# A change to a kernel

A Trainium2 kernel in Tile for eight cores. Each change is traced through the code before it is run; then its result is given, and at the end why.

## The inputs

From the reference program:

~~~python
kernel_name = 'mk_adj_ffn_d2_adj_r2_845830'
~~~

The reference program's inputs, by name, type and shape, before any split over the cores:

~~~text
x: bfloat16 [2048, 256]
adj: bfloat16 [2048, 2048]
L0_gnn_Wgcn1: bfloat16 [256, 256]
L0_gnn_bgcn1: bfloat16 [256]
L0_gnn_Wgcn12: bfloat16 [256, 256]
L0_gnn_bgcn12: bfloat16 [256]
L0_ffn_Wg: bfloat16 [256, 16]
L0_ffn_bg: bfloat16 [16]
L0_ffn_W1: bfloat16 [16, 256, 1024]
L0_ffn_b1: bfloat16 [16, 1024]
L0_ffn_W2: bfloat16 [16, 1024, 256]
L0_ffn_b2: bfloat16 [16, 256]
L0_ffn_gamma: bfloat16 [256]
L0_ffn_beta: bfloat16 [256]
L1_gnn_W: bfloat16 [256, 256]
L1_ffn_Wg: bfloat16 [256, 8]
L1_ffn_W1: bfloat16 [8, 256, 1024]
L1_ffn_b1: bfloat16 [8, 1024]
L1_ffn_W2: bfloat16 [8, 1024, 256]
L1_ffn_b2: bfloat16 [8, 256]
~~~

## The kernel

This version passes the check below. Parts that the changes do not touch are left out, as marked.

~~~python
from concourse import bass, mybir
from concourse.masks import make_identity
BF = mybir.dt.bfloat16
F32 = mybir.dt.float32
I32 = mybir.dt.int32
A = mybir.AluOpType
AF = mybir.ActivationFunctionType
ET = mybir.EngineType
G = [list(range(8))]
CORES = ("core_a", "core_b", "hbm")
EPS = 1e-5
LOW, HIGH = -3.0e38, 3.0e38
LAYERS = {
# ... lines 14 to 22 left out
def kernel(tc, ins, outs):
# ... lines 24 to 30 left out
    ):
        def mm(shape, dt=F32):
            return pmm.tile(shape, dt, tag="mm", name="mm")
        def sb(shape, dt=F32, name=None):
            return cst.tile(shape, dt, name=name)
        x0 = sb([128, 2, 256], BF, "x0")
        nc.sync.dma_start(out=x0[:], in_=ins["x"].rearrange("(h p) d -> p h d", p=128))
        ad = [sb([128, 2, 512], BF, f"ad{c}") for c in range(4)]
        for c in range(4):
            nc.sync.dma_start(out=ad[c][:], in_=ins["adj"][:, c * 512:(c + 1) * 512].rearrange("(h p) j -> p h j", p=128))
        def wload(name):
            w = sb([128, 2, 256], BF, "w_" + name)
            nc.sync.dma_start(out=w[:], in_=ins[name].rearrange("(k p) d -> p k d", p=128))
            return w
        def bcast(name, n):
            t = sb([128, n], BF, "b_" + name)
            nc.sync.dma_start(out=t[:], in_=ins[name].rearrange("(o n) -> o n", o=1).broadcast_to([128, n]))
            return t
        wg1 = wload("L0_gnn_Wgcn1")
        gb1 = sb([1, 256], BF, "gb1")
        nc.sync.dma_start(out=gb1[:], in_=ins["L0_gnn_bgcn1"].rearrange("(o n) -> o n", o=1))
        wg2 = wload("L0_gnn_Wgcn12")
        gb2 = bcast("L0_gnn_bgcn12", 256)
        wgr = {}
        for L in LAYERS:
            E = LAYERS[L][0]
            wgr[L] = sb([128, 2, E], BF, "wg" + L)
# ... lines 58 to 61 left out
        for L, (E, el, _, _) in LAYERS.items():
            b1r[L] = sb([8 * el, 128], BF, "b1r" + L)
            for l in range(el):
                nc.sync.dma_start(out=b1r[L][8 * l:8 * l + 8, :],
                                  in_=ins[L + "_ffn_b1"][bass.ds(pid * el + l, 1), :].rearrange("e (m p) -> (e m) p", p=128))
            b2s[L] = sb([E, 256], BF, "b2" + L)
# ... lines 68 to 71 left out
        w1s = {L: sb([128, v[1], 2, 1024], BF, "w1" + L) for L, v in LAYERS.items()}
        w2s = {L: sb([128, v[1], 8, 256], BF, "w2" + L) for L, v in LAYERS.items()}
        def load_experts(L, after):
            el = LAYERS[L][1]
            w1, w2 = w1s[L], w2s[L]
            nc.gpsimd.tensor_copy(w1[0:1, 0, 0, 0:1], after[0:1, 0, 0:1])
            nc.sync.dma_start(out=w1[:], in_=ins[L + "_ffn_W1"][bass.ds(pid * el, el)].rearrange("e (k p) n -> p e k n", p=128))
            nc.sync.dma_start(out=w2[:], in_=ins[L + "_ffn_W2"][bass.ds(pid * el, el)].rearrange("e (m p) d -> p e m d", p=128))
        wz = sb([128, 512], BF, "wz")
        nc.vector.memset(wz[:], 1.0)
        ones = wz[:, :128]
        idb = sb([128, 128], BF, "idb")
        make_identity(nc, idb[:])
        mhalf = sb([128, 4], F32, "mhalf")
        nc.vector.memset(mhalf[:], -0.5)
        idf = sb([128, 128], F32, "idf")
        nc.vector.tensor_copy(idf[:], idb[:])
        cmean = sb([128, 128], F32, "cmean")
        nc.vector.memset(cmean[:], 1.0 / 256)
        tri = sb([128, 128], BF, "tri")
        nc.gpsimd.memset(tri[:], 1.0)
        nc.gpsimd.affine_select(out=tri[:], in_=tri[:], compare_op=A.is_ge, fill=0.0, base=0,
                                pattern=[[1, 128]], channel_multiplier=-1)
        lgs = {L: sb([128, 2, v[0] + 6], F32, "lg" + L) for L, v in LAYERS.items()}
        for L in LAYERS:
            nc.vector.memset(lgs[L][:], LOW)
        pw = pwm.tile([128, 512], F32, name="pw")
# ... lines 99 to 104 stand in the diff
            st = wk.tile([128, 2, 6], F32, name="st")
            mv = wk.tile([128, 2, 2], F32, name="mv" + tag)
            ve = wk.tile([128, 2], F32, name="ve")
            rs = wk.tile([128, 2], F32, name="rs" + tag)
            for h in range(2):
                nc.vector.bn_stats(st[:, h], srcs[h])
            for h in range(2):
                nc.vector.bn_aggr(mv[:, h], st[:, h])
            if epsv is None:
                nc.vector.tensor_scalar(ve[:], mv[:, :, 1], EPS, None, A.add)
            else:
                nc.vector.tensor_tensor(ve[:], mv[:, :, 1], epsv, A.add)
            rsq(rs[:], ve[:], 2)
# ... lines 118 to 124 stand in the diff
            pt = mm([128, 2, 256], BF)
            for kk in range(2):
                for h in range(2):
                    o = (g % 2) * 256 + kk * 128
                    nc.tensor.transpose(pt[:, kk, h * 128:(h + 1) * 128], ad[g // 2][:, h, o:o + 128], idb[:])
            if eng == "v":
                nc.vector.tensor_copy(AT[g][:], pt[:])
            else:
                nc.scalar.copy(AT[g][:], pt[:])
        def deg_group(g):
            for h in range(2):
                for kk in range(2):
                    nc.tensor.matmul(pd[:, h:h + 1], AT[g][:, kk, h * 128:(h + 1) * 128], ones[:, 0:1],
                                     start=g == 0 and kk == 0 and h == 0, stop=g == 7 and kk == 1, skip_group_check=True)
        mv, rs = stats([x0[:, 0], x0[:, 1]], None, "a")
        at_group(0, "s")
        at_group(1, "s")
# ... lines 142 to 176 stand in the diff
                                                       repeat="R p d -> S p R d") for h in range(2)]
                for h in range(2):
                    cc.wait_inc(cc.sems[h], incs[h], acquire=[sb_out[h][:]])
        def half_tiles(name, dt=F32):
            return [sb([128, 256], dt, f"{name}{h}") for h in range(2)]
        def ev_tiles(name):
            return [sb([128, 8, 256], BF, f"{name}{h}") for h in range(2)]
        wcs = {}
        for L in LAYERS:
# ... lines 186 to 240 stand in the diff
        load_experts("L0", ev1[1])
        ev2 = ev_tiles("ev2")
        send_ag("g2", h1, ev2)
        def rows_gate(L, pl, rows):
            pt = [mm([128, 2, 128]) for h in range(2)]
            rT = [wk.tile([128, 2, 128], F32, name=f"rT{h}") for h in range(2)]
            for h in range(2):
                for k in range(2):
                    nc.tensor.transpose(pt[h][:, k], rows[h][:, k * 128:(k + 1) * 128], idf[:])
            nc.scalar.copy(rT[0][:], pt[0][:])
            nc.vector.tensor_copy(rT[1][:], pt[1][:])
            for h in range(2):
                for k in range(2):
                    nc.tensor.matmul(pl[:, h], rT[h][:, k], wcs[L][:, k], start=h == 0 and k == 0, stop=False, skip_group_check=True)
        pz = [mm([128, 256]) for h in range(2)]
        pl = mm([128, 2, 16])
        for h in range(2):
            nc.tensor.matmul(pz[h][:], idf[:], xbs[h][:], start=True, stop=False, skip_group_check=True)
        pwc = mm([128, 2, 16])
        for k in range(2):
            for d in range(2):
                nc.tensor.matmul(pwc[:, k], w12T[:, d, k * 128:(k + 1) * 128], wcs["L0"][:, d], start=d == 0, stop=d == 1)
        rows_gate("L0", pl, xbs)
        wch = sb([128, 2, 16], BF, "wch")
        wcl = sb([128, 2, 16], BF, "wcl")
        nc.vector.tensor_copy(wch[:], pwc[:])
        nc.vector.tensor_tensor(wcl[:], pwc[:], wch[:], A.subtract)
        b1s = {}
        for L, (E, el, _, _) in LAYERS.items():
            pt = mm([128, 8 * el], BF)
            nc.tensor.transpose(pt[:], b1r[L][:], idb[:8 * el, :8 * el])
            b1s[L] = sb([128, 8 * el], F32, "b1" + L)
            nc.scalar.copy(b1s[L][:], pt[:])
        iot = {}
        for c0, cw in ((0, 80), (64, 64)):
            t = sb([128, cw, 8], BF, f"iota{c0}")
# ... lines 277 to 290 stand in the diff
                    for r in range(8):
                        nc.tensor.matmul(pa[dh][:], ev[p][:, r, dh * 128:(dh + 1) * 128], AT[r][:, p],
                                         start=p == 0 and r == 0 and own is None, stop=p == 1 and r == 7,
                                         skip_group_check=True)
            nc.scalar.copy(aT[0][:], pa[0][:])
            nc.vector.tensor_copy(aT[1][:], pa[1][:])
            return aT
        def select(L):
            E, el, units, cap = LAYERS[L]
            lg = lgs[L]
            m8 = wk.tile([128, 2, 8], F32, name="m8")
            mr = wk.tile([128, 2, E + 6], F32, name="mr" + L)
            mask = wk.tile([128, 2, E], BF, name="mask" + L)
            for h in range(2):
                nc.vector.max(m8[:, h], lg[:, h, :E])
            nc.vector.memset(m8[:, :, 2:8], LOW)
            for h in range(2):
                nc.vector.match_replace(mr[:, h], m8[:, h], lg[:, h], HIGH)
            nc.vector.tensor_tensor(mask[:], mr[:, :, :E], lg[:, :, :E], A.not_equal)
            pp = mm([128, 2, E])
# ... lines 311 to 320 stand in the diff
            for i, (l, c0, cw) in enumerate(units):
                Ps.append(wk.tile([128, 2, cw, 8], BF, name=f"P{i}", tag=f"P{i}", bufs=1))
                Xs.append(wk.tile([128, 8, 2, cw], BF, name=f"Xs{i}", tag=f"Xs{i}", bufs=1))
                Xr.append(sb([128, 8, 2, cw], BF, f"Xr{L}{i}"))
            with tc.collective(replica_groups=G, shared_outs=[t[:] for t in Xr], sems=nu) as cc:
# ... lines 326 to 333 stand in the diff
                    n = 0
                    for b in range(nb):
                        for k in range(2):
                            pxs = mm([128, cb, 8])
                            for h in range(2):
                                nc.tensor.matmul(pxs[:].rearrange("p c d -> p (c d)"), f[h][:, k * 128:(k + 1) * 128],
                                                 Ps[i][:, h, b * cb:(b + 1) * cb].rearrange("p c d -> p (c d)"),
                                                 start=h == 0, stop=h == 1)
                            src = pxs[:].rearrange("p c d -> p d c")
                            dst = Xs[i][:, :, k, b * cb:(b + 1) * cb]
                            if n == 3 or (i == 1 and n % 2 == 1):
                                nc.vector.tensor_copy(dst, src)
                            else:
                                nc.scalar.copy(dst, src)
                            n += 1
                    incs.append(cc.remote_dma_broadcast_einops(
                        Xr[i][:].rearrange("p r k c -> p r (k c)"), Xs[i][:].rearrange("p r k c -> p r (k c)"),
                        remote_sem=cc.sems[i], rearrange="R p S f -> S p R f"))
                for i in range(nu):
                    cc.wait_inc(cc.sems[i], incs[i], acquire=[Xr[i][:]])
            return Ps, Xr
        def gates(L, m8, mask, rs):
            E, el, units, cap = LAYERS[L]
            lg = lgs[L]
            nm = wk.tile([128, 2], F32, name="nm")
            ex = wk.tile([128, 2, E], F32, name="ex" + L)
            sm = wk.tile([128, 2], F32, name="sm")
            gt = wk.tile([128, 2, E], F32, name="gt" + L)
            if rs is None:
                nc.vector.tensor_scalar(nm[:], m8[:, :, 0], -1.0, None, A.mult)
            else:
                nc.vector.scalar_tensor_tensor(nm[:], m8[:, :, 0], -1.0, rs[:], A.mult, A.mult)
            for h in range(2):
                nc.scalar.activation(ex[:, h], lg[:, h, :E], AF.Exp, bias=nm[:, h:h + 1],
                                     scale=1.0 if rs is None else rs[:, h:h + 1], accum_out=sm[:, h:h + 1])
            rsm = wk.tile([128, 2], F32, name="rsm")
            nc.vector.reciprocal(rsm[:], sm[:])
            for h in range(2):
                nc.vector.scalar_tensor_tensor(gt[:, h], ex[:, h], rsm[:, h:h + 1], mask[:, h], A.mult, A.mult)
            gtb = wk.tile([128, 2, E], BF, name="gtb" + L)
            if L == "L1":
                dm = wk.tile([128, 1], F32, name="dm")
                nc.scalar.activation(dm[:], sm[:, 0:1], AF.Gelu)
                tv = wk.tile([128, 2], F32, name="tv")
                nc.vector.reduce_sum(tv[:], gt[:], axis=mybir.AxisListType.X)
                nc.vector.tensor_scalar(tv[:], tv[:], 1e-6, None, A.add)
                nc.vector.reciprocal(tv[:], tv[:])
                for h in range(2):
                    nc.vector.tensor_scalar(gtb[:, h], gt[:, h], tv[:, h:h + 1], None, A.mult)
            else:
                nc.vector.tensor_copy(gtb[:], gt[:])
            pgt = mm([E, 256], BF)
            for h in range(2):
                nc.tensor.transpose(pgt[:, h * 128:(h + 1) * 128], gtb[:, h], idb[:])
            gT = wk.tile([E, 256], BF, name="gT" + L)
            nc.scalar.copy(gT[:], pgt[:])
# ... lines 390 to 412 stand in the diff
                        for h in range(2):
                            nc.tensor.transpose(pt[:, k, h * 128:(h + 1) * 128], f[h][:, k * 128:(k + 1) * 128], idb[:])
                    nc.vector.tensor_copy(fT[:], pt[:])
                    br = ov.tile([8 * E, 128], BF, name="br", bufs=1)
                    nc.sync.dma_start(out=br[:], in_=ins[L + "_ffn_b1"].rearrange("e (m p) -> (e m) p", p=128))
                    pb = mm([128, 8 * E], BF)
                    nc.tensor.transpose(pb[:], br[:], idb[:8 * E, :8 * E])
                    ba = ov.tile([128, 8 * E], F32, name="ba", bufs=1)
                    nc.vector.tensor_copy(ba[:], pb[:])
                    for e in range(E):
                        we1 = ov.tile([128, 2, 1024], BF, name="we1")
                        we2 = ov.tile([128, 8, 256], BF, name="we2")
                        nc.sync.dma_start(out=we1[:], in_=ins[L + "_ffn_W1"][e].rearrange("(k p) n -> p k n", p=128))
                        nc.sync.dma_start(out=we2[:], in_=ins[L + "_ffn_W2"][e].rearrange("(m p) d -> p m d", p=128))
                        ht = ov.tile([128, 8, 256], BF, name="hto")
                        for m in range(8):
                            ps = mm([128, 256])
                            for k in range(2):
                                nc.tensor.matmul(ps[:], we1[:, k, m * 128:(m + 1) * 128], fT[:, k], start=k == 0, stop=k == 1)
                            nc.scalar.activation(ht[:, m], ps[:], act, bias=ba[:, e * 8 + m:e * 8 + m + 1])
                        for h in range(2):
                            py = mm([128, 256])
# ... lines 435 to 465 stand in the diff
                    for q in range(qn):
# ... lines 467 to 477 stand in the diff
                if i == nu - 1:
                    c = (nq + 1) // 2
                    pieces += [(i, 0, c), (i, c, nq)]
# ... lines 481 to 504 stand in the diff
                if j == len(pieces) - 1:
                    warm(2)
                for h in range(2):
                    for q in range(q0, q1):
# ... lines 509 to 515 stand in the diff
                                 skip_group_check=True)
        for dh in range(2):
            for h in range(2):
# ... lines 519 to 526 stand in the diff
        f0b = half_tiles("f0b", BF)
        m8, mask, pos, pp = select("L0")
        nc.vector.scalar_tensor_tensor(nmr[:], mv[:, :, 0], -1.0, rs[:], A.mult, A.mult)
# ... lines 530 to 549 stand in the diff
        vec = wk.tile([128, 2], F32, name="vec")
        st = wk.tile([128, 2, 6], F32, name="st")
        x2 = half_tiles("x2")
        x2t = half_tiles("x2t")
        h2 = half_tiles("h2", BF)
        def half_stats(src, mvx, vex, rsx, h):
            nc.vector.bn_stats(st[:, h], src)
# ... lines 557 to 564 stand in the diff
        rsd = wk.tile([128, 2], F32, name="rsd")
        ved = wk.tile([128, 2], F32, name="ved")
        st = wk.tile([128, 2, 6], F32, name="st")
# ... lines 568 to 573 stand in the diff
            nc.vector.tensor_tensor(sc[:, h:h + 1], rsd[:, h:h + 1], dis1[:, h:h + 1], A.mult)
            nc.vector.scalar_tensor_tensor(nb[:, h:h + 1], mvd[:, h, 0:1], -1.0, sc[:, h:h + 1], A.mult, A.mult)
            nc.scalar.activation(h2[h][:], x2[h][:], AF.Identity, scale=sc[:, h:h + 1], bias=nb[:, h:h + 1])
        ev3 = ev_tiles("ev3")
        send_ag("g3", h2, ev3)
        x2s = half_tiles("x2s")
        for h in range(2):
# ... lines 581 to 587 stand in the diff
            for j in range(2):
                nc.tensor.matmul(pzT[j][:], wgl[:, dh, j * 128:(j + 1) * 128], aT[dh][:], start=dh == 0, stop=dh == 1)
        for dh in range(2):
            for h in range(2):
                nc.tensor.matmul(pz[h][:], aT[dh][:, h * 128:(h + 1) * 128], wgl[:, dh], start=dh == 0, stop=dh == 1)
        rT = [wk.tile([128, 256], F32, name=f"rTz{j}") for j in range(2)]
        nc.scalar.activation(rT[0][:], pzT[0][:], AF.Relu)
        nc.vector.tensor_scalar(rT[1][:], pzT[1][:], 0.0, None, A.max)
        for j in range(2):
# ... lines 597 to 626 stand in the diff
        fin = ev_tiles("fin")
        send_ag("fin", x4, fin)
        for h in range(2):
            nc.sync.dma_start(out=outs[0].rearrange("(r h p) d -> h p r d", p=128, h=2)[h], in_=fin[h][:])
~~~

## The check

Each version is built for the chip and then run in the instruction-level simulator with its race detector on. The run must end, and the outputs must be finite and agree with the reference within bounds. A version can fail by a data race, a semaphore race, a deadlock, NaN or inf, wrong values, a read of memory that it has not written, or a refusal by the build. The simulator fills memory that was never written with NaN and refuses most reads of bytes that still belong to an earlier tile. Tile gives a tile its slot at its first write; tiles of one tag take their slots in the order in which the code first writes them, while other ready work may be reordered; a deadlock over slots is found when the kernel is built.

## Change 1, to the kernel above

~~~diff
--- before.py
+++ after.py
@@ -99,6 +99,9 @@
         def warm(n, cols=512):
             for _ in range(n):
                 nc.tensor.matmul(pw[:, :cols], ones, wz[:, :cols], start=True, stop=True)
+        def tick(col, n):
+            nc.tensor.matmul(pw[0:1, :16], col, idf[:, :16], start=True, stop=True)
+            warm(n)
         def rsq(out, in_, n):
             nc.gpsimd.tensor_tensor(out, in_, mhalf[:, :n], A.pow)
         def stats(srcs, epsv, tag):
@@ -118,7 +121,7 @@
             return mv, rs
         def norm(out, src, mv, rs, h):
             nc.vector.tensor_scalar(out, src, mv[:, h, 0:1], rs[:, h:h + 1], A.subtract, A.mult)
-        warm(8)
+        warm(6)
         AT = [sb([128, 2, 256], BF, f"AT{g}") for g in range(8)]
         pd = mm([128, 2])
         def at_group(g, eng):
@@ -142,35 +145,36 @@
         hx = sb([128, 2, 256], BF, "hx")
         for h in range(2):
             norm(hx[:, h], x0[:, h], mv, rs, h)
-        at_group(2, "s")
+        at_group(2, "v")
+        at_group(3, "s")
         phx = mm([128, 2, 256], BF)
         for k in range(2):
             for h in range(2):
                 nc.tensor.transpose(phx[:, k, h * 128:(h + 1) * 128], hx[:, h, k * 128:(k + 1) * 128], idb[:])
         hxT = sb([128, 2, 256], BF, "hxT")
         nc.vector.tensor_copy(hxT[:], phx[:])
+        at_group(4, "v")
         deg_group(0)
-        at_group(3, "s")
         deg_group(1)
-        at_group(4, "v")
+        at_group(5, "s")
         deg_group(2)
+        deg_group(3)
+        at_group(6, "v")
+        at_group(7, "v")
+        deg_group(4)
+        deg_group(5)
         pS = [mm([128, 256]) for h in range(2)]
         for h in range(2):
             for k in range(2):
                 nc.tensor.matmul(pS[h][:], hxT[:, k, h * 128:(h + 1) * 128], wg1[:, k], start=k == 0, stop=k == 1)
-        at_group(5, "s")
-        deg_group(3)
-        at_group(6, "v")
-        deg_group(4)
-        at_group(7, "s")
-        for g in (5, 6, 7):
-            deg_group(g)
+        deg_group(6)
+        deg_group(7)
         degs = sb([128, 2, 2], F32, "degs")
+        disb = sb([128, 2, 2], F32, "disb")
+        dis, dis1 = disb[:, 0], disb[:, 1]
         nc.vector.tensor_copy(degs[:, 0], pd[:])
+        rsq(dis, degs[:, 0], 2)
         nc.vector.tensor_scalar(degs[:, 1], pd[:], 1.0, None, A.add)
-        disb = sb([128, 2, 2], F32, "disb")
-        rsq(disb[:].rearrange("p a b -> p (a b)"), degs[:].rearrange("p a b -> p (a b)"), 4)
-        dis, dis1 = disb[:, 0], disb[:, 1]
         def send_ag(name, parts, sb_out):
             with tc.collective(replica_groups=G, shared_outs=[t[:] for t in sb_out], sems=2) as cc:
                 incs = [cc.remote_dma_broadcast_einops(sb_out[h][:], parts[h][:], remote_sem=cc.sems[h],
@@ -186,55 +190,55 @@
             E = LAYERS[L][0]
             wf = sb([128, 2, E], F32, "wgf" + L)
             nc.scalar.copy(wf[:], wgr[L][:])
-            wcs[L] = (wf, sb([128, 2, E], F32, "wgc" + L))
+            wc = sb([128, 2, E], F32, "wgc" + L)
+            pc = mm([128, E])
+            for k in range(2):
+                nc.tensor.matmul(pc[:], cmean[:], wf[:, k], start=k == 0, stop=k == 1)
+            nc.vector.tensor_tensor(wc[:], wf[:], pc[:].unsqueeze(1).broadcast_to([128, 2, E]), A.subtract)
+            wcs[L] = wc
+        rdeg = sb([128, 2], F32, "rdeg")
+        nc.vector.reciprocal(rdeg[:], degs[:, 0])
         s1 = half_tiles("s1", BF)
         nc.vector.tensor_scalar(s1[0][:], pS[0][:], dis[:, 0:1], None, A.mult)
         nc.scalar.activation(s1[1][:], pS[1][:], AF.Copy, scale=dis[:, 1:2])
         ev1 = ev_tiles("ev1")
         send_ag("g1", s1, ev1)
-        rdeg = sb([128, 2], F32, "rdeg")
-        nc.vector.reciprocal(rdeg[:], degs[:, 0])
-        sdeg = sb([128, 2, 2], F32, "sdeg")
-        nc.vector.tensor_tensor(sdeg[:], degs[:], disb[:], A.mult)
-        pr = mm([1, 256])
-        for h in range(2):
-            nc.tensor.transpose(pr[:, h * 128:(h + 1) * 128], sdeg[:, 0, h:h + 1], idf[:])
-        sdh = sb([1, 256], BF, "sdh")
-        sdl = sb([1, 256], BF, "sdl")
-        nc.vector.tensor_copy(sdh[:], pr[:])
-        nc.vector.tensor_tensor(sdl[:], pr[:], sdh[:], A.subtract)
-        pz1 = [mm([128, 256]) for h in range(2)]
-        for h in range(2):
-            hs = slice(h * 128, (h + 1) * 128)
-            nc.tensor.matmul(pz1[h][:], sdh[:, hs], gb1[:], start=True, stop=False, skip_group_check=True)
-            nc.tensor.matmul(pz1[h][:], sdl[:, hs], gb1[:], start=False, stop=False, skip_group_check=True)
-        epd = sb([128, 2, 2], F32, "epd")
-        nc.vector.tensor_scalar(epd[:], degs[:], EPS, None, A.mult)
-        xbs = half_tiles("xbs")
-        for h in range(2):
-            nc.vector.tensor_tensor(xbs[h][:], x0[:, h], gb2[:], A.add)
-        for h in range(2):
-            nc.vector.tensor_scalar(xbs[h][:], xbs[h][:], sdeg[:, 0, h:h + 1], None, A.mult)
-        for L in LAYERS:
-            E = LAYERS[L][0]
-            wf, wc = wcs[L]
-            pc = mm([128, E])
-            for k in range(2):
-                nc.tensor.matmul(pc[:], cmean[:], wf[:, k], start=k == 0, stop=k == 1)
-            nc.vector.tensor_tensor(wc[:], wf[:], pc[:].unsqueeze(1).broadcast_to([128, 2, E]), A.subtract)
-        wcs = {L: v[1] for L, v in wcs.items()}
         pwt = mm([128, 2, 256], BF)
         for k in range(2):
             for d in range(2):
                 nc.tensor.transpose(pwt[:, d, k * 128:(k + 1) * 128], wg2[:, k, d * 128:(d + 1) * 128], idb[:])
         w12T = sb([128, 2, 256], F32, "w12T")
         nc.scalar.copy(w12T[:], pwt[:])
-        warm(3)
+        warm(10)
+        rsq(dis1, degs[:, 1], 2)
+        sdeg = sb([128, 2, 2], F32, "sdeg")
+        nc.vector.tensor_tensor(sdeg[:, 0], degs[:, 0], dis, A.mult)
+        pr = mm([1, 256])
+        for h in range(2):
+            nc.tensor.transpose(pr[:, h * 128:(h + 1) * 128], sdeg[:, 0, h:h + 1], idf[:])
+        sdh = sb([1, 256], BF, "sdh")
+        sdl = sb([1, 256], BF, "sdl")
+        nc.vector.tensor_copy(sdh[:], pr[:])
+        nc.vector.tensor_tensor(sdl[:], pr[:], sdh[:], A.subtract)
+        epd = sb([128, 2, 2], F32, "epd")
+        nc.vector.tensor_scalar(epd[:], degs[:], EPS, None, A.mult)
+        xbs = half_tiles("xbs")
+        for h in range(2):
+            nc.vector.tensor_tensor(xbs[h][:], x0[:, h], gb2[:], A.add)
+        for h in range(2):
+            nc.vector.tensor_scalar(xbs[h][:], xbs[h][:], sdeg[:, 0, h:h + 1], None, A.mult)
+        nc.vector.tensor_tensor(sdeg[:, 1], degs[:, 1], dis1, A.mult)
+        pz1 = [mm([128, 256]) for h in range(2)]
         for p in range(2):
             for r in range(8):
                 for h in range(2):
                     nc.tensor.matmul(pz1[h][:], AT[r][:, p, h * 128:(h + 1) * 128], ev1[p][:, r],
-                                     start=False, stop=p == 1 and r == 7, skip_group_check=True)
+                                     start=p == 0 and r == 0, stop=p == 1 and r == 7, skip_group_check=True)
+            if p == 0:
+                for h in range(2):
+                    hs = slice(h * 128, (h + 1) * 128)
+                    for sd in (sdh, sdl):
+                        nc.tensor.matmul(pz1[h][:], sd[:, hs], gb1[:], start=False, stop=False, skip_group_check=True)
         h1 = half_tiles("h1", BF)
         nc.scalar.activation(h1[0][:], pz1[0][:], AF.Relu, scale=rdeg[:, 0:1])
         nc.vector.tensor_scalar(h1[1][:], pz1[1][:], rdeg[:, 1:2], 0.0, A.mult, A.max)
@@ -277,14 +281,14 @@
             nc.gpsimd.iota(t[:], pattern=[[1, cw], [0, 8]], base=1 + c0, channel_multiplier=0,
                            allow_small_or_imprecise_dtypes=True)
             iot[c0] = t
-        def agg_T(ev, own):
+        def agg_T(ev, own, fill):
             pa = [mm([128, 256]) for d in range(2)]
             if own is not None:
                 for dh in range(2):
                     for h in range(2):
                         nc.tensor.matmul(pa[dh][:, h * 128:(h + 1) * 128], own[h][:, dh * 128:(dh + 1) * 128], idb[:],
                                          start=h == 0, stop=False, skip_group_check=True)
-            warm(3)
+            warm(fill)
             aT = [wk.tile([128, 256], BF, name=f"aT{d}") for d in range(2)]
             for p in range(2):
                 for dh in range(2):
@@ -311,10 +315,11 @@
             nc.tensor.matmul(pp[:, 0], tri[:], mask[:, 0], start=True, stop=True)
             nc.tensor.matmul(pp[:, 1], ones, mask[:, 0], start=True, stop=False)
             nc.tensor.matmul(pp[:, 1], tri[:], mask[:, 1], start=False, stop=True)
-            pos = wk.tile([128, 2, E], BF, name="pos" + L)
-            nc.vector.tensor_tensor(pos[:], pp[:], mask[:], A.mult)
+            pos = wk.tile([128, 2, el, 8], BF, name="pos" + L)
+            nc.vector.tensor_tensor(pos[:], pp[:].rearrange("p h (d l) -> p h l d", l=el),
+                                    mask[:].rearrange("p h (d l) -> p h l d", l=el), A.mult)
             return m8, mask, pos, pp
-        def dispatch(L, pos, f):
+        def dispatch(L, pos, f, mid):
             E, el, units, cap = LAYERS[L]
             nu = len(units)
             Ps, Xr, Xs = [], [], []
@@ -326,8 +331,9 @@
                 incs = []
                 for i, (l, c0, cw) in enumerate(units):
                     for h in range(2):
-                        pv = pos[:, h].rearrange("p (d l) -> p l d", l=el)[:, l]
+                        pv = pos[:, h, l]
                         nc.vector.tensor_tensor(Ps[i][:, h], iot[c0][:, :cw], pv.unsqueeze(1).broadcast_to([128, cw, 8]), A.is_equal)
+                mid()
                 for i, (l, c0, cw) in enumerate(units):
                     nb = 2 if cw * 8 > 512 else 1
                     cb = cw // nb
@@ -390,23 +396,26 @@
             return gtb, gT
         def gated_selection(L, Ps, gtb):
             E, el, units, cap = LAYERS[L]
-            Pg = []
+            Pg, parts = [], []
             for i, (l, c0, cw) in enumerate(units):
                 nq = cw // 16
                 pg = wk.tile([128, 2, nq, 8, 16], BF, name=f"Pg{i}", tag=f"Pg{i}", bufs=1)
                 for h in range(2):
-                    src = Ps[i][:, h].rearrange("p (q a) r -> p q r a", a=16)
-                    gsrc = gtb[:, h].rearrange("p (r l) -> p l r", l=el)[:, l].unsqueeze(1).unsqueeze(3).broadcast_to([128, nq, 8, 16])
-                    nc.vector.tensor_tensor(pg[:, h], src, gsrc, A.mult)
+                    def part(i=i, l=l, h=h, nq=nq, pg=pg):
+                        src = Ps[i][:, h].rearrange("p (q a) r -> p q r a", a=16)
+                        gsrc = gtb[:, h].rearrange("p (r l) -> p l r", l=el)[:, l].unsqueeze(1).unsqueeze(3).broadcast_to([128, nq, 8, 16])
+                        nc.vector.tensor_tensor(pg[:, h], src, gsrc, A.mult)
+                    parts.append(part)
                 Pg.append(pg)
-            return Pg
+            return Pg, parts
         def overflow(L, cnt, pos, gtb, f, res, act):
             E, el, units, cap = LAYERS[L]
             n = nc.values_load(cnt[127:128, 0:1].bitcast(I32), min_val=0, max_val=float_bits(512.0))
             with tc.If(n > float_bits(cap + 0.5)):
                 with tc.sbuf_pool(name="ov" + L, bufs=1) as ov:
                     over = ov.tile([128, 2, E], F32, name="over", bufs=1)
-                    nc.vector.scalar_tensor_tensor(over[:], pos[:], cap + 0.5, gtb[:], A.is_gt, A.mult)
+                    nc.vector.scalar_tensor_tensor(over[:].rearrange("p h (d l) -> p h l d", l=el), pos[:], cap + 0.5,
+                                                   gtb[:].rearrange("p h (d l) -> p h l d", l=el), A.is_gt, A.mult)
                     fT = ov.tile([128, 2, 256], BF, name="fT", bufs=1)
                     pt = mm([128, 2, 256], BF)
                     for k in range(2):
@@ -435,31 +444,33 @@
                             for m in range(8):
                                 nc.tensor.matmul(py[:], ht[:, m, h * 128:(h + 1) * 128], we2[:, m], start=m == 0, stop=m == 7)
                             nc.vector.scalar_tensor_tensor(res[h][:], py[:], over[:, h, e:e + 1], res[h][:], A.mult, A.add)
-        def experts(L, Xr, Pg, gT, res, act):
+        def experts(L, Xr, Pg, parts, gT, res, act):
             E, el, units, cap = LAYERS[L]
             nu = len(units)
             w1, w2, b1, b2 = w1s[L], w2s[L], b1s[L], b2s[L]
+            parts = list(parts)
             hts, GTs = [], []
-            for i, (l, c0, cw) in enumerate(units):
+            def ffn1(i, m):
+                l, c0, cw = units[i]
                 nq = cw // 16
                 nsh = 2 if cw * 8 > 512 else 1
                 sw = 8 // nsh
-                ht = wk.tile([128, 8, nq, 8, 16], BF, name="ht", tag="ht", bufs=2)
-                hts.append(ht)
-                for m in range(8):
-                    bb = b1[:, l * 8 + m:l * 8 + m + 1]
-                    for sh in range(nsh):
-                        ps = mm([128, nq, sw, 16])
-                        for k in range(2):
-                            rhs = Xr[i][:, sw * sh:sw * (sh + 1), k].rearrange("p s (q a) -> p q s a", a=16)
-                            nc.tensor.matmul(ps[:], w1[:, l, k, m * 128:(m + 1) * 128], rhs, start=k == 0, stop=k == 1)
-                        dst = ht[:, m, :, sw * sh:sw * (sh + 1)]
-                        if act == AF.Gelu or sh == 0:
-                            nc.scalar.activation(dst, ps[:], act, bias=bb)
-                        else:
-                            nc.vector.tensor_scalar(dst, ps[:], bb, 0.0, A.add, A.max)
-                gtt = wk.tile([128, nq, 256], BF, name=f"GT{i}", tag=f"GT{i}", bufs=1)
-                GTs.append(gtt)
+                bb = b1[:, l * 8 + m:l * 8 + m + 1]
+                fill = bool(parts) and m % 2 == 1
+                for sh in range(nsh):
+                    ps = mm([128, nq, sw, 16])
+                    for k in range(2):
+                        rhs = Xr[i][:, sw * sh:sw * (sh + 1), k].rearrange("p s (q a) -> p q s a", a=16)
+                        nc.tensor.matmul(ps[:], w1[:, l, k, m * 128:(m + 1) * 128], rhs, start=k == 0, stop=k == 1)
+                    dst = hts[i][:, m, :, sw * sh:sw * (sh + 1)]
+                    if act == AF.Gelu or sh == 0 or fill:
+                        nc.scalar.activation(dst, ps[:], act, bias=bb)
+                    else:
+                        nc.vector.tensor_scalar(dst, ps[:], bb, 0.0, A.add, A.max)
+                if fill:
+                    parts.pop(0)()
+            def transpose_gates(i):
+                nq = units[i][2] // 16
                 for q0 in range(0, nq, 4):
                     qn = min(4, nq - q0)
                     pg = mm([128, qn, 256], BF)
@@ -467,11 +478,11 @@
                         for h in range(2):
                             nc.tensor.transpose(pg[:, q, h * 128:(h + 1) * 128],
                                                 Pg[i][:, h, q0 + q].rearrange("p r a -> p (r a)"), idb[:])
-                    nc.vector.tensor_copy(gtt[:, q0:q0 + qn], pg[:])
-            po = [mm([128, 256]) for h in range(2)]
-            for h in range(2):
-                nc.tensor.matmul(po[h][:], idf[:], res[h][:], start=True, stop=False, skip_group_check=True)
-                nc.tensor.matmul(po[h][:], gT[:, h * 128:(h + 1) * 128], b2[:], start=False, stop=False, skip_group_check=True)
+                    nc.vector.tensor_copy(GTs[i][:, q0:q0 + qn], pg[:])
+            for i, (l, c0, cw) in enumerate(units):
+                nq = cw // 16
+                hts.append(wk.tile([128, 8, nq, 8, 16], BF, name="ht", tag="ht", bufs=2))
+                GTs.append(wk.tile([128, nq, 256], BF, name=f"GT{i}", tag=f"GT{i}", bufs=1))
             pieces = []
             for i, (l, c0, cw) in enumerate(units):
                 nq = cw // 16
@@ -481,24 +492,55 @@
                 else:
                     pieces.append((i, 0, nq))
             Yr = [sb([128, q1 - q0, 256], BF, f"Yr{L}{j}") for j, (i, q0, q1) in enumerate(pieces)]
+            Ys = [wk.tile([128, q1 - q0, 256], BF, name=f"Ys{j}", tag=f"Ys{j}", bufs=1) for j, (i, q0, q1) in enumerate(pieces)]
+            count = [0]
+            def ffn2(j, q):
+                i, q0, q1 = pieces[j]
+                l = units[i][0]
+                py = mm([128, 256])
+                for m in range(8):
+                    nc.tensor.matmul(py[:], hts[i][:, m, q].rearrange("p s a -> p (s a)"), w2[:, l, m], start=m == 0, stop=m == 7)
+                if count[0] % 2 == 0 or act == AF.Gelu and i == 0:
+                    nc.vector.tensor_copy(Ys[j][:, q - q0], py[:])
+                else:
+                    nc.scalar.copy(Ys[j][:, q - q0], py[:])
+                count[0] += 1
+            for m in range(8):
+                ffn1(0, m)
+            while parts:
+                parts.pop(0)()
+            po = [mm([128, 256]) for h in range(2)]
             with tc.collective(replica_groups=G, shared_outs=[t[:] for t in Yr], sems=len(pieces)) as cc:
                 incs = []
-                n = 0
-                for j, (i, q0, q1) in enumerate(pieces):
-                    l = units[i][0]
-                    ys = wk.tile([128, q1 - q0, 256], BF, name=f"Ys{j}", tag=f"Ys{j}", bufs=1)
-                    for q in range(q0, q1):
-                        py = mm([128, 256])
-                        for m in range(8):
-                            nc.tensor.matmul(py[:], hts[i][:, m, q].rearrange("p s a -> p (s a)"), w2[:, l, m],
-                                             start=m == 0, stop=m == 7)
-                        if n % 2 == 0:
-                            nc.vector.tensor_copy(ys[:, q - q0], py[:])
-                        else:
-                            nc.scalar.copy(ys[:, q - q0], py[:])
-                        n += 1
-                    incs.append(cc.remote_dma_broadcast_einops(Yr[j][:], ys[:], remote_sem=cc.sems[j],
+                def send(j):
+                    incs.append(cc.remote_dma_broadcast_einops(Yr[j][:], Ys[j][:], remote_sem=cc.sems[j],
                                                                rearrange="R (S a) q d -> S (R a) q d"))
+                nq0 = units[0][2] // 16
+                if act == AF.Gelu:
+                    transpose_gates(0)
+                    for m in range(8):
+                        ffn1(1, m)
+                        if m >= 2 and m % 2 == 0:
+                            ffn2(0, m // 2 - 1)
+                    transpose_gates(1)
+                    ffn2(0, nq0 - 1)
+                    send(0)
+                else:
+                    for m in range(8):
+                        ffn1(1, m)
+                        if m == 1:
+                            transpose_gates(0)
+                    transpose_gates(1)
+                    for q in range(nq0):
+                        ffn2(0, q)
+                    send(0)
+                for h in range(2):
+                    nc.tensor.matmul(po[h][:], idf[:], res[h][:], start=True, stop=False, skip_group_check=True)
+                    nc.tensor.matmul(po[h][:], gT[:, h * 128:(h + 1) * 128], b2[:], start=False, stop=False, skip_group_check=True)
+                for j in range(1, len(pieces)):
+                    for q in range(*pieces[j][1:]):
+                        ffn2(j, q)
+                    send(j)
                 for j in range(len(pieces)):
                     cc.wait_inc(cc.sems[j], incs[j], acquire=[Yr[j][:]])
             for j, (i, q0, q1) in enumerate(pieces):
@@ -509,7 +551,7 @@
                         nc.tensor.matmul(po[h][:], GTs[i][:, q, h * 128:(h + 1) * 128], Yr[j][:, q - q0], start=False,
                                          stop=j == len(pieces) - 1 and q == q1 - 1, skip_group_check=True)
             return po
-        aT = agg_T(ev2, None)
+        aT = agg_T(ev2, None, 5)
         for dh in range(2):
             for h in range(2):
                 nc.tensor.matmul(pz[h][:], aT[dh][:, h * 128:(h + 1) * 128], wg2[:, dh], start=False, stop=dh == 1,
@@ -519,8 +561,9 @@
                 for w in (wch, wcl):
                     nc.tensor.matmul(pl[:, h], aT[dh][:, h * 128:(h + 1) * 128], w[:, dh], start=False,
                                      stop=dh == 1 and w is wcl, skip_group_check=True)
-        warm(4)
+        warm(6)
         mv, rs = stats([pz[0][:], pz[1][:]], epd[:, 0], "b")
+        tick(rs[:, 0:1], 6)
         for h in range(2):
             nc.vector.scalar_tensor_tensor(lgs["L0"][:, h, :16], pl[:, h], rs[:, h:h + 1], bg[:], A.mult, A.add)
         nmr = wk.tile([128, 2], F32, name="nmr")
@@ -530,20 +573,23 @@
         for h in range(2):
             nc.scalar.activation(f0b[h][:], pz[h][:], AF.Identity, scale=rs[:, h:h + 1], bias=nmr[:, h:h + 1])
         warm(4)
-        Ps, Xr = dispatch("L0", pos, f0b)
+        cnt = wk.tile([128, 1], F32, name="cnt")
         f0 = half_tiles("f0")
+        got = []
+        def mid():
+            nc.vector.reduce_max(cnt[:], pp[:, 1], axis=mybir.AxisListType.X)
+            got.append(gates("L0", m8, mask, None))
+        Ps, Xr = dispatch("L0", pos, f0b, mid)
+        gtb, gT = got[0]
         for h in range(2):
             nc.scalar.activation(f0[h][:], pz[h][:], AF.Identity, scale=rs[:, h:h + 1], bias=nmr[:, h:h + 1])
-        gtb, gT = gates("L0", m8, mask, None)
-        cnt = wk.tile([128, 1], F32, name="cnt")
-        nc.vector.reduce_max(cnt[:], pp[:, 1], axis=mybir.AxisListType.X)
+        warm(6)
+        overflow("L0", cnt, pos, gtb, f0b, f0, AF.Relu)
         x1b = half_tiles("x1b")
         for h in range(2):
             nc.vector.scalar_tensor_tensor(x1b[h][:], pz[h][:], dis[:, h:h + 1], bet[:], A.mult, A.add)
-        Pg = gated_selection("L0", Ps, gtb)
-        warm(4)
-        overflow("L0", cnt, pos, gtb, f0b, f0, AF.Relu)
-        po = experts("L0", Xr, Pg, gT, f0, AF.Relu)
+        Pg, parts = gated_selection("L0", Ps, gtb)
+        po = experts("L0", Xr, Pg, parts, gT, f0, AF.Relu)
         load_experts("L1", ev2[1])
         mvc = wk.tile([128, 2, 2], F32, name="mvc")
         rsc = wk.tile([128, 2], F32, name="rsc")
@@ -557,8 +603,10 @@
             nc.vector.bn_aggr(mvx[:, h], st[:, h])
             nc.vector.tensor_scalar(vex[:, h:h + 1], mvx[:, h, 1:2], EPS, None, A.add)
             rsq(rsx[:, h:h + 1], vex[:, h:h + 1], 1)
+        warm(5)
         for h in range(2):
             half_stats(po[h][:], mvc, vec, rsc, h)
+        tick(vec[:, 1:2], 5)
         for h in range(2):
             nc.vector.scalar_tensor_tensor(x2t[h][:], po[h][:], mvc[:, h, 0:1], gam[:], A.subtract, A.mult)
         mvd = wk.tile([128, 2, 2], F32, name="mvd")
@@ -568,6 +616,7 @@
         for h in range(2):
             nc.vector.scalar_tensor_tensor(x2[h][:], x2t[h][:], rsc[:, h:h + 1], x1b[h][:], A.mult, A.add)
             half_stats(x2[h][:], mvd, ved, rsd, h)
+            tick(ved[:, h:h + 1], 5)
         sc = wk.tile([128, 2], F32, name="sc")
         nb = wk.tile([128, 2], F32, name="nb")
         for h in range(2):
@@ -581,7 +630,7 @@
             nc.vector.tensor_scalar(x2s[h][:], x2[h][:], sdeg[:, 1, h:h + 1], None, A.mult)
         pl = mm([128, 2, 8])
         rows_gate("L1", pl, x2s)
-        aT = agg_T(ev3, h2)
+        aT = agg_T(ev3, h2, 4)
         pzT = [mm([128, 256]) for j in range(2)]
         pz = [mm([128, 256]) for h in range(2)]
         for dh in range(2):
@@ -597,30 +646,33 @@
             for h in range(2):
                 nc.tensor.matmul(pl[:, h], rT[j][:, h * 128:(h + 1) * 128], wcs["L1"][:, j], start=False, stop=j == 1,
                                  skip_group_check=True)
-        warm(3)
+        warm(4)
         u3 = half_tiles("u3")
-        nc.vector.scalar_tensor_tensor(u3[0][:], pz[0][:], 0.0, x2s[0][:], A.max, A.add)
+        for h in range(2):
+            nc.vector.scalar_tensor_tensor(u3[h][:], pz[h][:], 0.0, x2s[h][:], A.max, A.add)
+        mv, rs = stats([u3[0][:], u3[1][:]], epd[:, 1], "e")
         nc.vector.tensor_copy(lgs["L1"][:, :, :8], pl[:])
         m8, mask, pos, pp = select("L1")
-        nc.vector.scalar_tensor_tensor(u3[1][:], pz[1][:], 0.0, x2s[1][:], A.max, A.add)
-        mv, rs = stats([u3[0][:], u3[1][:]], epd[:, 1], "e")
         f1b = half_tiles("f1b", BF)
         nmr = wk.tile([128, 2], F32, name="nmr")
         nc.vector.scalar_tensor_tensor(nmr[:], mv[:, :, 0], -1.0, rs[:], A.mult, A.mult)
         for h in range(2):
             nc.scalar.activation(f1b[h][:], u3[h][:], AF.Identity, scale=rs[:, h:h + 1], bias=nmr[:, h:h + 1])
-        warm(3)
-        Ps, Xr = dispatch("L1", pos, f1b)
+        warm(5)
+        cnt = wk.tile([128, 1], F32, name="cnt")
         x3 = half_tiles("x3")
+        got = []
+        def mid():
+            nc.vector.reduce_max(cnt[:], pp[:, 1], axis=mybir.AxisListType.X)
+            got.append(gates("L1", m8, mask, rs))
+        Ps, Xr = dispatch("L1", pos, f1b, mid)
+        gtb, gT = got[0]
         for h in range(2):
             nc.scalar.activation(x3[h][:], u3[h][:], AF.Copy, scale=dis1[:, h:h + 1])
-        gtb, gT = gates("L1", m8, mask, rs)
-        cnt = wk.tile([128, 1], F32, name="cnt")
-        nc.vector.reduce_max(cnt[:], pp[:, 1], axis=mybir.AxisListType.X)
-        Pg = gated_selection("L1", Ps, gtb)
-        warm(4)
+        warm(8)
         overflow("L1", cnt, pos, gtb, f1b, x3, AF.Gelu)
-        po = experts("L1", Xr, Pg, gT, x3, AF.Gelu)
+        Pg, parts = gated_selection("L1", Ps, gtb)
+        po = experts("L1", Xr, Pg, parts, gT, x3, AF.Gelu)
         x4 = half_tiles("x4", BF)
         nc.vector.tensor_copy(x4[0][:], po[0][:])
         nc.scalar.copy(x4[1][:], po[1][:])
~~~

### Trace

**Step 1. Inventory, in diff order.**
- `tick` is new. It writes `pw[0:1, :16]` and then warms; the first `warm(8)` becomes `warm(6)`.
- `at_group`/`deg_group` are reordered, some evacuations change engine, and `rsq` runs on `dis` alone at first.
- The `wcs` block and `rdeg` move before `s1`. `sdeg`, `pr`, `sdh`/`sdl`, `epd` and `xbs` move after `send_ag("g1")`. The bias matmuls into `pz1` move after the p = 0 sweep.
- `agg_T` gains `fill`. `pos` becomes `[128, 2, el, 8]`. `dispatch` gains `mid`, which runs `gates` inside the collective.
- `gated_selection` returns closures. `overflow` uses rearranged views.
- `experts` is split into `ffn1`, `transpose_gates`, `ffn2` and `send`, with `po` written inside the collective.
- In the tail: ticks, `x1b` after `overflow`, and stats "e" before `select("L1")`.

**Step 2. `tick`.** Stationary `col` is `[128,1]` fp32 and moving `idf[:, :16]` is `[128,16]` fp32, so the output is `[1,16]`, matching `pw[0:1, :16]`. Are the columns written first? `rs[:, 0:1]` comes from `rsq` in `stats`. `vec[:, 1:2]` comes from `half_stats(..., 1)`, and `ved[:, h:h+1]` from the same trip's `half_stats`. All three are. `pw` has its own pool, and every write to it has `start=True`, so clearing has_written bits there harms no open group. Could PE stall in a cycle? Each column depends on matmuls issued earlier, so no.

**Step 3. Degrees.** The `deg_group` order is still 0 to 7. The only `start` is g=0, kk=0, h=0. Column 1 then finds its bit clear and overwrites, as the Trainium skill's PSUM page states for a matmul without `first_mm`. Is each `AT[g]` produced before use? `at_group(3)` precedes `deg_group(3)`; 6 and 7 precede `deg_group(6)` and `(7)`. `pd` is one mm slot held from `deg_group(0)` to the `degs[:, 1]` write. Around it only rotating `pt` tiles, `phx` and two `pS` are live: four slots at most need to be held together.

**Step 4. Split `disb`.** `dis` is `[128,2]`, `degs[:, 0]` is `[128,2]` and `mhalf[:, :2]` matches. `dis1` is written by `rsq(dis1, degs[:, 1], 2)` before `sdeg[:, 1]`, and its other readers (`sc`, `x3`) come later still. `sdeg[:, 0]` precedes the transposes and `xbs`; `sdeg[:, 1]` precedes `x2s`. GPSIMD touches only SBUF here.

**Step 5. `wcs`.** Each `pc` is one bank, written by two matmuls with `cmean` and `wf` and read once. `wcs[L]` is now the tile itself, and `rows_gate` and `pwc` index it as `wcs[L][:, k]`, which agrees.

**Step 6. `pz1`.** With p=0, r=0, each h starts its own tile over all 128×256. r=1..7 accumulate. The K=1 bias matmuls for `sdh` and `sdl` then add with `start=False`, and p=1 continues up to the stop at r=7. Does starting h=1 clear h=0's bits? Separate mm tiles are padded to separate banks, so no. The sum has the same terms as before. `sdh`/`sdl` are written earlier, from `pr`.

**Step 7. `pos` layout.** The old index was e = d·el + l. `"p h (d l) -> p h l d"` gives pos[h, l, d] for the same e, and `pos[:, h, l]` is the `[128,8]` row formerly sliced out. Only `pp` is in PSUM, so the one-PSUM-input rule holds. In `overflow`, the out and gtb views carry the same permutation; each operand has three free dims (2, el, 8). Could three free dims be too many? The Trainium skill names three-dimensional patterns for the two-tensor form, with partitions carried separately as an active-channel count, so three fit. `over[:, h, e]` is read later in the original order, and is filled in that order.

**Step 8. `mid`.** `dispatch` calls it after the `Ps` writes. The names `pp`, `m8`, `mask` and, for L1, `rs` are bound before the call. `cnt` is created before it, and `got[0]` is filled before it is read. Slots in L0: `pz` takes two, `pp` one, `pgt` one, plus rotating `pxs`. `pgt`'s transposes depend on `gtb`, whose chain uses `lgs`, `m8` and `mask` only; nothing there waits on a later `pxs`. `pp` is freed by `reduce_max`. No cycle appears.

**Step 9. `overflow` then `x1b`.** `f0` is written before `overflow` modifies it, and is read by the residual matmul afterwards. `pz` keeps two slots across the If; inside it `pt`, `pb`, `ps`, `py` are each evacuated before the next need. `x1b` then releases `pz`.

**Step 10. Closures in `parts`.** The default arguments bind i, l, h, nq and pg, avoiding late binding. With two units there are four parts. `ffn1(0, m)` pops at m=1, 3, 5, 7: four pops, and `while parts` drains any remainder. Both Pg tiles are therefore written before either `transpose_gates`.

**Step 11. `experts` coverage.** `LAYERS` is left out. The printed iota widths are 80 at c0=0 and 64 at c0=64. L0 with two local experts fits cw=80 (nq=5); a layer with a second block at c0=64 must have a first block of 64, or positions 65–80 would be selected twice in the passing version. So Gelu has nq0=4: m=2, 4, 6 call `ffn2(0, 0)`, `(0, 1)`, `(0, 2)`, then `ffn2(0, 3)`; `Ys[0]` is complete before `send(0)`. Relu loops all five. The remaining pieces split the last unit, for nq=4 into (0,2) and (2,4), and `range(*pieces[j][1:])` covers them. A first width of 80 in L1 would leave q=3 unwritten, but that contradicts the passing selection.

Semaphores: `send` appends in order 0, 1, 2, matching `incs[j]` and `cc.sems[j]`.

**Step 12. Slots in `experts`.** `po` takes slots only at its residual matmul, after the unit FFNs. Both `ht` tiles live together under `bufs=2`. `ps` for L1 is 4·8·16 = 512 fp32, one bank; for L0 it is 5·4·16 = 320. `Ys` and `Pg` with `bufs=1` wait in L1 for L0's finished readers.

**Step 13. Stats "e" first.** `u3` for both halves, `epd[:, 1]` and the stats need no select result. `mv` and `rs` are then used by `nmr`, `gates` and `f1b`, with no rebinding between. `pl` is still copied into `lgs` before `select`.

**Step 14. Weighing.** No fault was found. The riskiest new access is the interleaved `ffn2(0, m // 2 - 1)` reading `hts[0]` and filling `Ys[0]`; it is closed by the complete `ffn1(0, m)` loop before it and `ffn2(0, nq0 - 1)` before `send(0)`. The remaining doubt is the unseen `LAYERS` table and the mm buffer count. The forecast is that the version passes.

Verdict before the run: it passes the check (chance of passing: 86 in 100).

### Result

The version was refused by the build.

~~~text
AssertionError: scalar_tensor_tensor: in1 lowers to [[32, 128], [16, 2], [1, 2], [2, 8]], which has 3 free dimensions of more than one element; the compiler back end takes at most two besides the partition dimension (contiguous dimensions merge: slice or rearrange the operand so that they do, or issue one scalar_tensor_tensor per outer index) (the compiler back end: "ScalarTensorTensor instruction requires 2D or 3D inputs")
~~~

## Trying a fix

The message refuses in1 of a scalar_tensor_tensor. The pattern [[32, 128], [16, 2], [1, 2], [2, 8]] is 128 partitions of 32 elements, then h, l and d: the view gtb[:].rearrange("p h (d l) -> p h l d", l=el) in overflow, with E = 16 and el = 2. Neither 16 against 1 nor 1 against 2 merges, so three free dimensions remain. The change set this off by reordering pos; the out view has the same shape. Step 7 carried a three-dimension allowance for the two-tensor form over to this instruction, which takes at most two. A repair must keep the element pairing within two free dimensions. One instruction per h does so and leaves the new pos layout alone. The other printed scalar_tensor_tensor calls have at most two free dimensions; the rearranged call in select is a tensor_tensor, built before this one.

~~~diff
--- before.py
+++ after.py
@@ -415,6 +415,7 @@
                 with tc.sbuf_pool(name="ov" + L, bufs=1) as ov:
                     over = ov.tile([128, 2, E], F32, name="over", bufs=1)
-                    nc.vector.scalar_tensor_tensor(over[:].rearrange("p h (d l) -> p h l d", l=el), pos[:], cap + 0.5,
-                                                   gtb[:].rearrange("p h (d l) -> p h l d", l=el), A.is_gt, A.mult)
+                    for h in range(2):
+                        nc.vector.scalar_tensor_tensor(over[:, h].rearrange("p (d l) -> p l d", l=el), pos[:, h], cap + 0.5,
+                                                       gtb[:, h].rearrange("p (d l) -> p l d", l=el), A.is_gt, A.mult)
                     fT = ov.tile([128, 2, 256], BF, name="fT", bufs=1)
                     pt = mm([128, 2, 256], BF)
~~~

With h fixed, out and in1 lower to l and d alone, [1, 2] and [2, 8] in L0, and pos[:, h] is contiguous. In L1 the same code serves its own el. The two instructions together write all of over before any expert reads it. No tile or slot is added. The refusal stopped the build inside overflow for L0, so the reworked experts and the whole L1 tail are still unbuilt; a slot deadlock or a wrong piece there is the remaining risk, judged modest. Chance of passing: 85 in 100.

The patched version deadlocked.

~~~text
concourse.bass_interp.DeadlockException: Deadlock detected!
Tile mm_663 (needed by I-655, BassTileConditionalBlock from kernel.py::414) is waiting for a slot of tag 'mm' (without tag= or offset=, a tile's tag is its name) of pool 'pmm' (bufs=7); only 2 of that tag's slots are held (by mm_418, mm_419), but this control-flow block can't start until as many are free as its body uses.
If the tiles on a line above must be live at the same time, raise bufs= for their tag or give some of them another tag.
Core 0, ins I-1590, InstTensorScalarPtr from kernel.py::591 deadlocked waiting for instruction I-655, BassTileConditionalBlock from kernel.py::414 to start in instruction I-1590
Core 0, ins I-1591, InstTensorScalarPtr from kernel.py::591 deadlocked waiting for instruction I-1590, InstTensorScalarPtr from kernel.py::591 to start in instruction I-1591
[cut]
~~~

### A second try, on top of the first

The first fault is gone: overflow now builds, and a fault that it hid shows. The conditional block, the tc.If in overflow, waits for as many free slots of tag mm as its body uses. Of bufs=7 two are held, by mm_418 and mm_419, so five free ones are too few. These two are in all likelihood the pair pz: the waiting I-1590 and I-1591 are two tensor_scalar-type instructions of one line, as the two x1b writes are, and these are the last readers of pz. The change moved them behind overflow, so the block waits for pz to be freed and the readers wait for the block. Step 9 looked only at tiles evacuated one by one inside. The writes must come first again; they need only pz, dis and bet. In L1 u3 has already read pz before its overflow. The message is cut.

~~~diff
--- before.py
+++ after.py
@@ -586,8 +586,8 @@
             nc.scalar.activation(f0[h][:], pz[h][:], AF.Identity, scale=rs[:, h:h + 1], bias=nmr[:, h:h + 1])
         warm(6)
+        x1b = half_tiles("x1b")
+        for h in range(2):
+            nc.vector.scalar_tensor_tensor(x1b[h][:], pz[h][:], dis[:, h:h + 1], bet[:], A.mult, A.add)
         overflow("L0", cnt, pos, gtb, f0b, f0, AF.Relu)
-        x1b = half_tiles("x1b")
-        for h in range(2):
-            nc.vector.scalar_tensor_tensor(x1b[h][:], pz[h][:], dis[:, h:h + 1], bet[:], A.mult, A.add)
         Pg, parts = gated_selection("L0", Ps, gtb)
         po = experts("L0", Xr, Pg, parts, gT, f0, AF.Relu)
~~~

Both f0 and x1b now read pz before the block, pp is freed by reduce_max in mid and pgt by the copy to gT, so all seven mm slots can be free when the block starts, as in the passing kernel. In L1 pl, pp and pz also have their last readers before overflow. Nothing is added to any pool. What stays open is the interleaved experts and the numerical result, neither of which has been run through to the end. Chance of passing: 88 in 100.

The patched version passed the check.

The run confirms both patches together; it was simulated, not run on a chip. The first hunk alone had already removed the refusal; the second was run only on top of it. The patch cures both faults and adds no wait beyond the passing kernel's. It gives up one part of the change, `x1b` after `overflow` in L0. The second try's "Step 9 looked only at tiles evacuated one by one inside" is false: the step also says "`pz` keeps two slots across the If".

## Why change 1 failed

The rule behind the first refusal is the message's own: a `scalar_tensor_tensor` takes at most two free dimensions, counted after merging. Before the change the call took `over[:]`, `pos[:]` and `gtb[:]`, all contiguous, so each merged to one. In L1 `el` is 1, so the rearranged views merge there as well.

The second rule is Tile's, as its message gives it: a conditional block starts only when as many slots of a tag are free as its body uses. It does not matter that the body's tiles are evacuated one after another. A slot that the block needs in order to start is never freed if the tile that holds it has its last reader behind the block and that reader waits for the block, as the message shows I-1590 waiting for I-655. Before the change the `x1b` writes stood ahead of `overflow("L0", ...)`, so `pz` had its last reader before the block.

On a chip. The build refuses this version, so no program exists and nothing reaches a chip.

The trace in hindsight. Step 7 reached the right line and asked the right question, "Could three free dims be too many?", then closed it wrongly. It rested on the Trainium skill's note of three-dimensional patterns for the two-tensor form. That layout has no immediates, while this call carries the immediate `cap + 0.5`, so the limit was assumed from another instruction form. The printed shapes gave the dimension count; the limit of two would have settled it. The step's "each operand has three free dims" also counts before merging, and `pos[:]` merges to one.

Step 9 saw the second fault's facts as well: `pz` held across the If, and `x1b` releasing it afterwards. It asked whether the slots suffice tile by tile, where the block claims its slots as a whole before it starts. Step 14's "No fault was found" follows from these two closures, though it did name the mm buffer count as a doubt.

Two smaller statements are wrong without bearing on either fault. Step 1 says that `sdeg`, `pr`, `sdh`/`sdl`, `epd` and `xbs` move after `send_ag("g1")`; they already stood after it, and the diff moves them behind the `w12T` copy and `warm(10)`. Step 12 puts the residual matmul into `po` "after the unit FFNs"; it follows both `ffn1` loops and the first unit's `ffn2`, but the last unit's `ffn2` pieces come after it. The patched version keeps both orders.

To carry over. When a layout change makes a `scalar_tensor_tensor` operand a permuted view, write out its [step, count] list after merging, per layer, and count at most two free dimensions; do not borrow the limit of another vector instruction form. When a reader moves behind a `tc.If`, check that no tile it alone can release holds a slot that the block must claim before it starts.
